# A change to a kernel

A Trainium2 kernel in raw Bass. Each change is traced through the code before it is run; then its result is given, and at the end why.

## The kernel

This version passes the check below. Parts that the changes do not touch are left out, as marked.

~~~python
from contextlib import ExitStack
import numpy as np
import concourse.bass as bass
from concourse import mybir
ALU = mybir.AluOpType
ACT = mybir.ActivationFunctionType
F32 = mybir.dt.float32
F32R = mybir.dt.float32r
BF16 = mybir.dt.bfloat16
I32 = mybir.dt.int32
U32 = mybir.dt.uint32
U8 = mybir.dt.uint8
AX_X = mybir.AxisListType.X
P = 128
# ... lines 15 to 22 left out
CLAMPED = "the tables are clamped to this range on the chip"
HEAD = 5
EPS = 1e-5
TWO_ONES = float(np.array([0x3F803F80], np.uint32).view(np.float32)[0])
class Tile:
    def __init__(self, i, c):
        self.i, self.c = i, c
    def n(self, plus=0):
        return self.c + plus if isinstance(self.i, int) else self.i * TURN + (self.c + plus)
    def laps(self, d, more=0):
        const = 16 * ((self.c + d) // 4 + more)
        return const if isinstance(self.i, int) else self.i * (4 * TURN) + const
    def since(self, first):
        return not isinstance(self.i, int) or self.c >= first
def build_program(nc, x, ctx_t, mask, gates, wq, wk, wv, w_router, fc1, fc2, gate_w, up_w, down_w, out):
    T, D = x.shape
# ... lines 39 to 45 stand in the diff
    R = T + P
    NULL_ROW = E * R
    NT = (2 * T + E * (P - 1)) // P
    NW = -(-NT // 8)
    ROW = D + 2
    CH = 4
    NCH = B // CH
    NJ = ISH // P
    xs = nc.dram_tensor("dispatched", (NULL_ROW + P, ROW), F32, kind="Internal").ap()
    ys = nc.dram_tensor("expert_rows", (2 * T, D), F32, kind="Internal").ap()
    x_view = x.rearrange("(b p) d -> p b d", p=P)
    out_view = out.rearrange("(b p) d -> p b d", p=P)
    y_view = ys.rearrange("(p b k) d -> p b k d", p=P, k=2)
    with ExitStack() as es:
        start = {}
        def sb(name, shape, dt=F32):
            start[name] = (nc.sbuf_base + 31) // 32 * 32
            return es.enter_context(nc.sbuf_tensor(name, shape, dt))
        def over(name, place, shape, words=0):
            return nc.alloc_sbuf_tensor_at(name, shape, F32R, offset=start[place] + 4 * words)
        def sem(name):
            return es.enter_context(nc.semaphore(name))
        row_s = sb("row_s", [P, 2, 4, ROW])
        ot_s = sb("ot_s", [P, HEADS * VW])
        att = sb("att", [P, D])
        past = sb("past", [1, NT, 8])
# ... lines 72 to 79 stand in the diff
        gate_s = sb("gate_s", [P, 2, ISH])
        up_s = sb("up_s", [P, 2, ISH])
# ... lines 82 to 88 stand in the diff
        q_rest, k_rest = work[:, 4 * D:6 * D], work[:, 6 * D:8 * D]
        q_pc = work[:, 8 * D:11 * D].bitcast(BF16).rearrange("p (s t) -> p s t", s=3)
        k_pc = work[:, 11 * D:14 * D].bitcast(BF16).rearrange("p (s t) -> p s t", s=3)
        stacks = sb("stacks", [P, 2, 2, HEADS, TG], BF16)
        q_st, k_st = stacks[:, 0], stacks[:, 1]
        v_s = sb("v_s", [P, 2, 2, VW * HEADS])
        probs = sb("probs", [P, 4, 8, P])
        hid_0 = sb("hid_0", [P, NJ, CH * P])
        sig_0 = sb("sig_0", [P, 2, CH * P])
        ident = sb("ident", [P, P])
        ident_b = sb("ident_b", [P, P], BF16)
        before = sb("before", [P, P], BF16)
        ones_b = sb("ones_b", [P, P], BF16)
        ones_r = sb("ones_r", [1, P])
        mask_u = sb("mask_u", [P, B // 4], U32)
        mask_f = sb("mask_f", [P, B])
# ... lines 105 to 168 left out
        fc2_hi, fc2_lo = over("fc2_hi", "probs", [P, 2 * E, D]), over("fc2_lo", "fc2_s", [P, 2 * E, D])
        gate_hi, gate_lo = over("gate_hi", "work", [P, 2, ISH]), over("gate_lo", "gate_s", [P, 2, ISH])
        up_hi, up_lo = over("up_hi", "work", [P, 2, ISH], 2 * ISH), over("up_lo", "up_s", [P, 2, ISH])
        down_hi, down_lo = over("down_hi", "work", [P, NJ, D], 4 * ISH), over("down_lo", "down_s", [P, NJ, D])
        xt_hi = over("xt_hi", "hid_0", [P, 4, CH * P])
        xt_lo = over("xt_lo", "xt_all", [P, 2, T])
# ... lines 175 to 177 left out
        o0 = 4 * D + 16
        hid_a = nc.alloc_sbuf_tensor_at("hid_a", [P, NJ, CH * P], F32, offset=start["work"] + 4 * o0)
        sig_a = nc.alloc_sbuf_tensor_at("sig_a", [P, CH * P], F32, offset=start["work"] + 4 * (o0 + NJ * CH * P))
        assert o0 + (NJ + 1) * CH * P <= 14 * D + 32
        assert start["ctx_s"] + 2 * 4 * 4 * ROW <= start["work"] + 4 * o0
        p_f = probs[:, :, :, :].rearrange("p a h t -> p (a h t)")
        y_in = [home[:, 8 * D * r:8 * D * (r + 1)].rearrange("p (t k d) -> p t k d", t=CH, k=2)
# ... lines 185 to 195 left out
        row_6 = nc.alloc_sbuf_tensor_at("row_6", [P, 4, ROW], F32, offset=start["ctx_s"])
        row_7 = nc.alloc_sbuf_tensor_at("row_7", [P, 4, ROW], F32, offset=start["ctx_s"] + 4 * 4 * ROW)
# ... lines 198 to 200 left out
        units = [(0, 1), (2, 3), (4, 5), (6,), (7,)]
        ended = {unit[-1]: u for u, unit in enumerate(units)}
# ... lines 203 to 205 left out
        y_out = v_s[:, :, :, :].rearrange("p a b c -> p (a b c)")[:, 0:4 * D].rearrange("p (r c) -> p r c", r=4)
        dst_u = slot_u[:, 0, :]
        ps = es.enter_context(nc.psum_tensor("ps", [P, 8, 512], F32))
# ... lines 209 to 211 left out
        ps_kq = ps[:, 5, :]
        ps_q0 = ps[:, 2, :]
        ps_v = ps[:, 6, :]
# ... lines 215 to 217 left out
        sums_0 = [ps[:, 5 + t // 2, D * (t % 2):D * (t % 2) + D] for t in range(CH)]
        sums = [ps[:, 4 + t, 0:D] for t in range(CH)]
        names = """x_in0 x_in1 x_rest ctx_in0 ctx_in1 wq_in wk_in wv_in kones_ok small_in wr_in ffn_in fc1_in fc2_in
            const_ok tanh_ok gates_done zero_row_ok v_ones_ok wr_ok
            ln1_var rs1_ok nm_ok xn_ok xnt_done xnt_ok k_done q_done v_done v_ok
# ... lines 223 to 234 left out
        S = {n: sem(n) for n in names}
# ... lines 236 to 240 left out
        wq_in, wk_in, wv_in, kones_ok = S["wq_in"], S["wk_in"], S["wv_in"], S["kones_ok"]
# ... lines 242 to 244 left out
        xn_ok, xnt_done, xnt_ok = S["xn_ok"], S["xnt_done"], S["xnt_ok"]
        k_done, q_done, v_done, v_ok = S["k_done"], S["q_done"], S["v_done"], S["v_ok"]
        k_ok, q_ok = [S["k1_ok"], S["k2_ok"], S["k3_ok"]], [S["q1_ok"], S["q2_ok"], S["q3_ok"]]
        kr_ok, qr_ok, nm_ok = S["kr_ok"], S["qr_ok"], S["nm_ok"]
        g0_done, u0_done, sig_taken, hid0_ok = S["g0_done"], S["u0_done"], S["sig_read"], S["hid0_ok"]
        ctx_in, qst, kst, rows_in, scat = two("ctx_in"), two("qst"), two("kst"), two("rows_in"), two("scat")
# ... lines 251 to 279 left out
        def live(g):
            return 0 <= g < G
# ... lines 282 to 292 left out
        def copied(taken, g):
            return 96 + 48 * (g // 2) if taken is kst else 96 * (g // 2 + 1)
        @block.sync
        def _(sp):
            sp.dma_start(x_all[:, 0:2, :], x_view[:, 0:2, :]).then_inc(x_in0, 16)
            def load_ctx(g):
                if g >= 2:
                    sp.wait_ge(k_done, g - 1)
                    sp.wait_ge(v_done, g - 1)
                sp.dma_start(ctx_s[:, g % 2], ctx_t[:, :, TG * g:TG * g + TG]).then_inc(ctx_in[g % 2], 16)
# ... lines 303 to 307 left out
            def stack_k(g, piece):
                sp.wait_ge(k_ok[piece], g + 1)
                for p, row in K_ROWS:
                    if p == piece and not (g >= 2 and p == 0):
                        sp.dma_start(k_st[row:PIECES * HD:PIECES, g % 2].rearrange("p h t -> p (h t)"),
                                     k_pc[:, p, :]).then_inc(kst[g % 2], 16)
            def stack_q(g, piece):
                sp.wait_ge(q_ok[piece], g + 1)
                for p, row in Q_ROWS:
                    if p == piece:
                        sp.dma_start(q_st[row:PIECES * HD:PIECES, g % 2].rearrange("p h t -> p (h t)"),
                                     q_pc[:, p, :]).then_inc(qst[g % 2], 16)
# ... lines 320 to 329 left out
            sp.dma_start(wv_s[:, :, :], wv).then_inc(wv_in, 16)
# ... lines 331 to 363 left out
            first = nc.values_load_multi_w_load_instructions(
# ... lines 365 to 380 left out
            expert_steps(sp, load_tile, lambda i, c, n: first if c == 0 else first_rows(i, c, n))
# ... lines 382 to 394 left out
        def _(pool):
# ... lines 396 to 408 left out
            nc.gpsimd.affine_select(out=tri_f[:, :, :], in_=tri_f[:, :, :], compare_op=ALU.is_ge, fill=0.0,
                                    base=0, pattern=[[1, 8], [-1, 8]], channel_multiplier=0).then_inc(const_ok, 1)
            nc.gpsimd.iota(e_i[:, :], pattern=[[1, 8]], base=0, channel_multiplier=0).then_inc(const_ok, 1)
            nc.gpsimd.iota(t_i[:, :], pattern=[[1, NT]], base=0, channel_multiplier=0).then_inc(const_ok, 1)
            nc.gpsimd.iota(bits[:, :], pattern=[[0, NW], [3, 8]], base=0, channel_multiplier=0).then_inc(const_ok, 1)
            nc.gpsimd.memset(eid_i[:, NT:8 * NW], 0).then_inc(const_ok, 1)
            nc.gpsimd.iota(dest_i[:, :], pattern=[[-4, 2], [-2, 2], [-1, 2]], base=2 * T,
                           channel_multiplier=-2 * B).then_inc(const_ok, 1)
            nc.gpsimd.memset(zrow[:, :], 0.0).then_inc(zero_row_ok, 1)
            pool.wait_ge(zero_row_ok, 1)
            nc.gpsimd.dma_start(xs[NULL_ROW:NULL_ROW + P, :], zrow[:, :]).then_inc(scat[1], 16)
            def power1(b0, b1, count):
                pool.wait_ge(ln1_var, count)
                nc.gpsimd.tensor_tensor(rs1[:, b0:b1], ve1[:, b0:b1], mhalf[:, b0:b1], ALU.pow).then_inc(rs1_ok, 1)
            def power2(g, j):
# ... lines 424 to 449 stand in the diff
                    for h in range(2):
                        pool.wait_ge(st_done[j][h], g - 1)
                for p, row in K_ROWS:
                    if p == 0:
                        nc.gpsimd.dma_start(k_st[row:PIECES * HD:PIECES, g % 2].rearrange("p h t -> p (h t)"),
                                            k_pc[:, p, :]).then_inc(khi[g % 2], 16)
            power1(0, 2, 1)
            power1(2, 4, 2)
# ... lines 458 to 483 stand in the diff
                r = t.c % 4
                tiles = held(pool, t.n(1))
                pool.wait_ge(pool_link, 5)
                pool.wait_ge(y_ok, tiles)
                pool.wait_ge(dst_ok, tiles)
                nc.gpsimd.indirect_dma_start(
                    ys, bass.IndirectOffsetOnAxis(dst_u[:, r:r + 1], 0), y_out[:, r, :], None,
                    bounds_check=2 * T - 1, oob_is_err=False).then_inc(ysc[r], 16)
                if isinstance(t.i, int) and t.c in (1, 3):
                    c = 2 + t.c // 2
                    tokens = slice(CH * P * c, CH * P * (c + 1))
                    pool.wait_ge(high_ok, c + 2)
                    low_half(xt_lo[:, :, tokens], xt_all[:, :, tokens], xt_hi[:, 2 * c - 4:2 * c - 2, :])
            for n, (low, w, high) in enumerate(((gate_lo, gate_s, gate_hi), (up_lo, up_s, up_hi),
                                                (down_lo, down_s, down_hi))):
# ... lines 499 to 506 left out
        def _(sa):
            sa.dma_start(wk_s[:, :, :, :], wk).then_inc(wk_in, 16)
# ... lines 509 to 512 left out
            def norm1(g):
                sa.wait_ge(nm_ok, min(g + 1, 3))
                if g:
                    sa.wait_ge(xnt_done, g)
                for j in range(2):
                    b = 2 * g + j
                    nc.scalar.activation(xn[:, j, :], x_all[:, b, :], ACT.Identity, bias=nm1[:, b:b + 1],
                                         scale=rm1[:, b:b + 1]).then_inc(xn_ok, 1)
            def first(g, done, taken, out, ready, whole=ps_kq):
                sa.wait_ge(done, g + 1)
                if g:
                    sa.wait_ge(taken[(g - 1) % 2], copied(taken, g - 1))
                if taken is kst and g >= 3:
                    sa.wait_ge(khi[(g - 1) % 2], 48 * ((g - 1) // 2))
                nc.scalar.activation(out[:, 0, :], whole, ACT.Copy).then_inc(ready, 1)
            def second(g, rest_ok, rest, out, ready):
                sa.wait_ge(rest_ok, g + 1)
                nc.scalar.activation(out[:, 1, :], rest, ACT.Copy).then_inc(ready, 1)
            def normed_t(g):
# ... lines 532 to 534 left out
                nc.scalar.activation(xn_t[:, :, :], ps_v.rearrange("p (k t) -> p k t", k=2),
                                     ACT.Copy).then_inc(xnt_ok, 1)
            def values_in(g):
                sa.wait_ge(v_done, g + 1)
# ... lines 539 to 545 left out
                nc.scalar.activation(dst, ps_v.rearrange("p (j h e) -> p j h e", j=2, h=HEADS), ACT.Copy,
                                     scale=tg[:, 0:1]).then_inc(v_ok, 1)
            def max_t(g, j):
                sa.wait_ge(maxt_done[j], g + 1)
                if g:
                    sa.wait_ge(rows_in[j], 16 * g)
                nc.scalar.activation(mx_t[:, j, :], ps_m, ACT.Copy).then_inc(maxt_ok[j], 1)
            def exp(g, j, h):
                sa.wait_ge(st_done[j][h], g + 1)
                if g:
                    sa.wait_ge(pv_done[j][h], g)
                nc.scalar.activation(probs[:, 2 * j + h], ps_t, ACT.Exp, scale=HD ** -0.5
                                     ).then_inc(probs_ok[j][h], 1)
# ... lines 559 to 565 left out
            def second_row(g, j):
                sa.wait_ge(xn2_ok[j], g + 1)
                nc.scalar.activation(rows_of[g][:, 2 * j + 1, 0:D], rows_of[g][:, 2 * j, 0:D],
                                     ACT.Copy).then_inc(dup_ok[j], 1)
            def tokens_t(g):
                sa.wait_ge(x2t_done, g + 1)
                nc.scalar.activation(xt_all[:, :, TG * g:TG * g + TG], ps_x, ACT.Copy).then_inc(xt_ok, 1)
            def second_score(g):
                if g not in ended:
                    return
                n = 2 * len(units[ended[g]])
# ... lines 577 to 591 left out
            norm1(0)
            normed_t(0)
            norm1(1)
            first(0, k_done, kst, k_pc, k_ok[0])
            second(0, kr_ok, k_rest, k_pc, k_ok[1])
            first(0, q_done, qst, q_pc, q_ok[0], ps_q0)
            second(0, qr_ok, q_rest, q_pc, q_ok[1])
            sa.wait_ge(q_ok[0], 1)
            for p, row in Q_ROWS:
                if p == 0:
                    sa.dma_start(q_st[row:PIECES * HD:PIECES, 0].rearrange("p h t -> p (h t)"),
                                 q_pc[:, p, :]).then_inc(qst[0], 16)
            values_in(0)
            normed_t(1)
            for s in range(2, G + 2):
                if live(s - 4):
                    exp(s - 4, 1, 1)
                if live(s - 5):
                    tokens_t(s - 5)
                if live(s - 2) and s > 2:
                    first(s - 2, q_done, qst, q_pc, q_ok[0])
                if live(s - 3):
                    max_t(s - 3, 0)
                if live(s - 2) and s > 2:
                    values_in(s - 2)
                    second(s - 2, qr_ok, q_rest, q_pc, q_ok[1])
                if live(s - 5):
                    second_row(s - 5, 0)
                if live(s - 1) and s > 2:
# ... lines 621 to 633 stand in the diff
                    tanh_0(0)
                if live(s - 1):
                    second(s - 1, kr_ok, k_rest, k_pc, k_ok[1])
                if live(s - 3):
                    heads_out(s - 3, 0)
                    exp(s - 3, 1, 0)
                if live(s - 5):
                    second_score(s - 5)
                    second_row(s - 5, 1)
                if live(s - 2):
                    load_experts(s - 2)
                if s in (2, 3, 4):
                    to, of = ((gate_s, gate_w), (up_s, up_w), (down_s, down_w))[s - 2]
                    sa.dma_start(to[:, :, :], of).then_inc(ffn_in, 16)
            def high_of_fc2(e):
                sa.wait_ge(fc2_in, 16 * E)
# ... lines 650 to 661 left out
            exp(g - 1, 1, 1)
            tokens_t(g - 2)
            max_t(g, 0)
# ... lines 665 to 667 left out
            max_t(g, 1)
            exp(g, 0, 0)
            second_row(g - 2, 1)
            exp(g, 0, 1)
# ... lines 672 to 674 left out
            exp(g, 1, 0)
            tokens_t(g - 1)
            exp(g, 1, 1)
# ... lines 678 to 719 left out
            def expert_y(t, d):
# ... lines 721 to 724 left out
                nc.scalar.activation(y_out[:, r, :], ps[:, 5 + r % 2, 0:D], ACT.Copy,
# ... lines 726 to 754 left out
        def _(ve):
# ... lines 756 to 778 left out
            def first_norm(b0, b1, count):
                ve.wait_ge(rs1_ok, count)
                link(nc.vector.tensor_tensor(rm1[:, b0:b1], rs1[:, b0:b1], mask_f[:, b0:b1], ALU.mult))
                nc.vector.scalar_tensor_tensor(nm1[:, b0:b1], mv1[:, b0:b1, 0], -1.0, rm1[:, b0:b1],
                                               ALU.mult, ALU.mult).then_inc(nm_ok, 1)
            def gated_0(j):
                ve.wait_ge(sig_ok, j + 1)
                nc.vector.scalar_tensor_tensor(sig_a[:, :], sig_a[:, :], 1.0, ps[:, BANKS_0[0], :], ALU.add, ALU.mult
                                               ).then_inc(sig_taken, 1)
            def times_0(j):
                ve.wait_ge(sig_taken, j + 1)
                ve.wait_ge(u0_done, j + 1)
                nc.vector.scalar_tensor_tensor(hid_a[:, j, :], sig_a[:, :], 0.5, ps[:, BANKS_0[1], :],
                                               ALU.mult, ALU.mult).then_inc(hid0_ok, 1)
            def rest(g, whole, high, low, last, out, ready):
                ve.wait_ge(high, g + 1)
# ... lines 795 to 800 stand in the diff
                    ve.wait_ge(pieces_ok[j], g)
                nc.vector.reduce_max(mx[:, j, 8 * h:8 * h + 8], ps_s, AX_X).then_inc(max_ok[j][h], 1)
            def pieces(g, j):
                ve.wait_ge(max_ok[j][0], g + 1)
                ve.wait_ge(max_ok[j][1], g + 1)
                if g:
                    ve.wait_ge(maxt_done[j], g)
                link(nc.vector.tensor_scalar(mx_pc[:, j, 0, :], mx[:, j, :], -1.0, None, ALU.mult))
                link(nc.vector.scalar_tensor_tensor(mx_rest[:, :], mx[:, j, :], -1.0, mx_pc[:, j, 0, :],
                                                    ALU.mult, ALU.subtract))
                link(nc.vector.tensor_copy(mx_pc[:, j, 1, :], mx_rest[:, :]))
                nc.vector.tensor_tensor(mx_pc[:, j, 2, :], mx_rest[:, :], mx_pc[:, j, 1, :],
                                        ALU.subtract).then_inc(pieces_ok[j], 1)
            atts = [att[:, :], att_1[:, :]]
            def attended(g, j):
                ve.wait_ge(ot_done[j], g + 1)
# ... lines 817 to 821 left out
            def residual(g, j):
                ve.wait_ge(o_read[j], g + 1)
                xb = x_all[:, 2 * g + j, :]
                link(nc.vector.tensor_tensor(xb, xb, atts[j], ALU.add))
                link(nc.vector.bn_stats(st2[:, :], xb))
                link(nc.vector.bn_aggr(mv2[:, g % 2, j, :], st2[:, :]))
                nc.vector.tensor_scalar(ve2[:, g % 2, j:j + 1], mv2[:, g % 2, j, 1:2], EPS, None, ALU.add
                                        ).then_inc(ln2_var[j], 1)
            def norm2(g, j):
                ve.wait_ge(rs2_ok[j], g + 1)
                if g == G - 2:
                    ve.wait_ge(v_done, G)
                    ve.wait_ge(q_ok[2], G)
                elif 4 <= g < G - 2:
                    ve.wait_ge(scat[0], 64 * 2)
                nc.vector.tensor_scalar(rows_of[g][:, 2 * j, 0:D], x_all[:, 2 * g + j, :], mv2[:, g % 2, j, 0:1],
                                        rs2[:, g % 2, j:j + 1], ALU.subtract, ALU.mult).then_inc(xn2_ok[j], 1)
            def logits(g):
                at = g - units[g // 2 if g < 6 else g - 3][0]
# ... lines 841 to 844 left out
            def choice(g):
                if g not in ended:
                    return
                n = 2 * len(units[ended[g]])
# ... lines 849 to 853 left out
                nc.vector.tensor_tensor(dif[:, 0:n, :], top[:, 0:n, 1:2], top[:, 0:n, 0:1], ALU.subtract
                                        ).then_inc(dif_ok, 1)
            def chosen(g):
                if g not in ended:
                    return
                n = 2 * len(units[ended[g]])
# ... lines 860 to 868 left out
            def places(g):
                if g not in ended:
                    return
                u, n = ended[g], 2 * len(units[ended[g]])
# ... lines 873 to 881 left out
                nc.vector.tensor_copy(slot_u[:, units[u][0]:g + 1, :].rearrange("p g m -> p (g m)"), slot_f[:, 0:2 * n]
# ... lines 883 to 886 left out
            def weights(g):
                if g not in ended:
                    return
                u, n = ended[g], 2 * len(units[ended[g]])
                ve.wait_ge(ex_ok, u + 1)
                link(nc.vector.tensor_scalar(den[:, 0:n, :], ex[:, 0:n, :], 1.0, None, ALU.add))
                link(nc.vector.reciprocal(sc1[:, 0:n, :], den[:, 0:n, :]))
                rows = rows_in_unit[u].rearrange("p (j k) c -> p j k c", k=2)
                link(nc.vector.tensor_scalar(rows[:, :, 0, D + 1:D + 2], sc1[:, 0:n, :], tg[:, 1:2], None, ALU.mult))
                nc.vector.tensor_tensor(rows[:, :, 1, D + 1:D + 2], rows[:, :, 0, D + 1:D + 2], ex[:, 0:n, :],
                                        ALU.mult).then_inc(dve_link, 1)
                links[0] += 1
                half = 4 * (u == len(units) - 1)
                nc.vector.tensor_copy(rows_in_unit[u][:, :, D], dest_f[:, half:half + 2 * n]).then_inc(w_ok, 1)
                ve.wait_ge(w_ok, u + 1)
                if n == 4:
                    link(nc.vector.tensor_scalar(dest_f[:, :], dest_f[:, :], -8.0, None, ALU.add))
            link(nc.vector.memset(v_s[:, :, :, :], 0.0))
            ones = v_s[:, :, :, :].rearrange("p a j (h e) -> p (a j h) e", e=VW)[:, :, HD:HD + 1]
            nc.vector.memset(ones, 1.0).then_inc(v_ones_ok, 1)
            ve.wait_ge(x_in0, 16)
            stats(0, 2)
            ve.wait_ge(small_in, 32)
            link(nc.vector.tensor_copy(mask_f[:, :], mask_u[:, :].bitcast(U8)))
            first_norm(0, 2, 1)
            ve.wait_ge(x_in1, 16)
            stats(2, 4)
# ... lines 914 to 919 stand in the diff
            first_norm(4, B, 3)
            ve.wait_ge(const_ok, 11)
            nc.vector.tensor_copy(e_f[:, :], e_i[:, :]).then_inc(dve_link, 1)
            nc.vector.tensor_copy(t_f[:, :], t_i[:, :]).then_inc(dve_link, 1)
            links[0] += 2
            link(nc.vector.tensor_copy(dest_f[:, :], dest_i[:, :]))
            link(nc.vector.tensor_scalar(er_f[:, :], e_f[:, :], float(R), None, ALU.mult))
            relink()
            for s in range(2, G + 2):
                if live(s - 2):
                    maxima(s - 2, 0, 0)
                if live(s - 5):
                    places(s - 5)
# ... lines 933 to 938 stand in the diff
                if live(s - 2):
                    maxima(s - 2, 0, 1)
                if live(s - 3):
                    attended(s - 3, 0)
                if live(s - 2):
                    pieces(s - 2, 0)
                if live(s - 3):
                    residual(s - 3, 0)
                if live(s - 2):
# ... lines 948 to 955 stand in the diff
                    maxima(s - 2, 1, 1)
                if live(s - 4):
# ... lines 958 to 963 stand in the diff
                    choice(s - 4)
# ... lines 965 to 974 stand in the diff
                    ve.wait_ge(down_done, c * CH + t + 1 if c >= 1 else (t | 1) + 1)
                    xb = x_all[:, at + t, :] if isinstance(at, int) else x_all[:, bass.ds(at + t, 1), :].rearrange(
                        "p a d -> p (a d)")
                    nc.vector.scalar_tensor_tensor(xb, banks[t], tg[:, 1:2], xb, ALU.mult, ALU.add
                                                   ).then_inc(base_ok, 1)
            def times(c, j):
                ve.wait_ge(sil_ok, j + 1)
                nc.vector.tensor_tensor(hid_1[:, j, :], ps[:, BANKS_1[j % 2][1], :], sil_sh[:, j % 2], ALU.mult
                                        ).then_inc(hid_ok, 1)
            def low_of_fc1(e):
                ve.wait_ge(fhi_ok, e + 1)
                nc.vector.tensor_tensor(fc1_lo[:, 2 * e:2 * e + 2, :], fc1_s[:, 2 * e:2 * e + 2, :],
                                        fc1_hi[:, 2 * e:2 * e + 2, :].bitcast(F32), ALU.subtract).then_inc(flo_ok, 1)
            def low_of_fc2(e):
                ve.wait_ge(f2hi_ok, e + 1)
                nc.vector.tensor_tensor(fc2_lo[:, 2 * e:2 * e + 2, :], fc2_s[:, 2 * e:2 * e + 2, :],
                                        fc2_hi[:, 2 * e:2 * e + 2, :].bitcast(F32), ALU.subtract).then_inc(f2lo_ok, 1)
            def table():
                ve.wait_ge(pos_done, len(units))
# ... lines 994 to 1024 left out
            weights(g - 2)
# ... lines 1026 to 1028 left out
            residual(g, 0)
# ... lines 1030 to 1032 left out
            residual(g, 1)
# ... lines 1034 to 1037 left out
            weights(g - 1)
# ... lines 1039 to 1044 left out
            weights(g)
# ... lines 1046 to 1061 left out
            def expert_rows(t, d):
# ... lines 1063 to 1066 left out
                nc.vector.tensor_tensor(xs_lo[:, par],
                                        ps[:, par, 0:2 * P].rearrange("p (k t) -> p k t", k=2),
                                        xs_hi[:, par].bitcast(F32), ALU.subtract).then_inc(xlo_ok, 1)
            def expert_dst(t, d):
# ... lines 1071 to 1074 left out
                nc.vector.tensor_copy(wt[:, r:r + 1], xs_in[:, r, D + 1:D + 2])
                nc.vector.tensor_scalar(dst_u[:, r:r + 1], xs_in[:, r, D:D + 1], -1.0, float(2 * T),
# ... lines 1077 to 1084 left out
            def expert_actt(t):
# ... lines 1086 to 1092 left out
                nc.vector.tensor_tensor(act_lo[:, par], whole, act_hi[:, par].bitcast(F32),
                                        ALU.subtract).then_inc(actt_ok, 1)
# ... lines 1095 to 1111 left out
            def low_of_hidden(c, j):
                ve.wait_ge(hhi_ok, (c - 2) * NJ + j + 1)
                nc.vector.tensor_tensor(hid_lo[:, j, :], sil_sh[:, j % 2], hid_hi[:, j, :].bitcast(F32),
                                        ALU.subtract).then_inc(hid_ok, 1)
# ... lines 1116 to 1131 left out
            add_expert(1, 1)
            product(3, 0)
            add_expert(2, 0)
            add_expert(2, 1)
            ve.wait_ge(y_added, 3)
            sum_and_add(2, 2 * CH, sums)
            low_of_hidden(3, 0)
            product(3, 1)
            low_of_hidden(3, 1)
            product(3, 2)
            add_expert(3, 0)
            low_of_hidden(3, 2)
            add_expert(3, 1)
            product(3, 3)
            low_of_hidden(3, 3)
            ve.wait_ge(y_added, NCH)
# ... lines 1148 to 1154 stand in the diff
                    pe.wait_ge(kr_ok, 1)
                else:
# ... lines 1157 to 1166 stand in the diff
                    pe.wait_ge(wq_in, 16)
                else:
                    pe.wait_ge(kr_ok, g + 1)
                whole = ps_kq if g else ps_q0
                for c in range(2):
                    for k in range(2):
                        last = nc.tensor.matmul(whole[:, TG * c:TG * c + TG], wq_s[:, k, c, :], xn_t[:, k, :],
                                                start=k == 0, stop=k == 1)
                last.then_inc(q_done, 1)
            def normed_t(g):
                if g:
                    pe.wait_ge(v_ok, g)
                pe.wait_ge(xn_ok, 2 * g + 2)
                for k in range(2):
                    for j in range(2):
                        at = TG * k + P * j
# ... lines 1183 to 1197 stand in the diff
                    pe.wait_ge(kst[g % 2], copied(kst, g))
                    if g >= 2:
                        pe.wait_ge(khi[g % 2], 48 * (g // 2))
                    if g:
                        pe.wait_ge(max_ok[1][1], g)
                elif h:
                    pe.wait_ge(max_ok[j][0], g + 1)
                else:
                    pe.wait_ge(max_ok[0][1], g + 1)
                for n in range(8):
                    at = (slice(0, PIECES * HD), g % 2, 8 * h + n, slice(P * j, P * j + P))
                    last = nc.tensor.matmul(ps_s[:, n, :], q_st[at], k_st[at], start=True, stop=True)
                last.then_inc(s_done[j][h], 1)
            def max_t(g, j):
                pe.wait_ge(pieces_ok[j], g + 1)
                if j:
                    pe.wait_ge(maxt_ok[0], g + 1)
                    if g >= 2:
                        pe.wait_ge(lg_read, g - 1)
                elif g == 0:
                    pe.wait_ge(tanh_ok, 1)
                else:
                    pe.wait_ge(maxt_ok[1], g)
                    if g >= 2:
                        pe.wait_ge(xt_ok, g - 1)
                nc.tensor.matmul(ps_m, mx_pc[:, j, :, :].rearrange("p c h -> p (c h)"), ident_b[:, :],
                                 is_transpose=True, start=True, stop=True).then_inc(maxt_done[j], 1)
# ... lines 1225 to 1261 left out
            def tokens_t(g):
# ... lines 1263 to 1267 left out
                if g >= 2:
                    pe.wait_ge(pos_read, g // 2 if g < G - 1 else len(units) - 1)
# ... lines 1270 to 1274 left out
            def router(g):
# ... lines 1276 to 1279 left out
                for j in range(2):
                    for k in range(2):
                        last = nc.tensor.matmul(ps_c[:, NV * j:NV * j + NV],
                                                xt_all[:, k, TG * g + P * j:TG * g + P * j + P], wr_s[:, k, :],
                                                start=k == 0, stop=k == 1)
                last.then_inc(router_done, 1)
            def positions(g):
                if g not in ended:
                    return
                u, n = ended[g], 2 * len(units[ended[g]])
# ... lines 1290 to 1330 left out
                if n % 4 == 3:
                    last.then_inc(gu_done, 1)
            def down_0(t):
                if t == 0:
                    pe.wait_ge(hid0_ok, NJ)
                for i in range(NJ):
                    last = nc.tensor.matmul(sums_0[t], hid_a[:, i, P * t:P * t + P], down_s[:, i, :],
                                            start=i == 0, stop=i == NJ - 1)
                last.then_inc(down_done, 1)
            pe.wait_ge(cum_ok, 1)
            def warm(count):
                for n in range(count):
                    nc.tensor.matmul(ps[:, 0, 0:P], ones_b[:, :], ones_b[:, :], start=True, stop=True)
            warm(56)
            pe.wait_ge(small_in, 32)
            pe.wait_ge(const_ok, 11)
# ... lines 1347 to 1358 stand in the diff
                if live(s - 1):
                    queries(s - 1)
                if live(s - 2):
                    scores(s - 2, 1, 0)
                    if s == G + 1:
                        shared_0(6)
                    max_t(s - 2, 0)
                if live(s - 3):
                    values(s - 3, 1, 0)
                    values(s - 3, 1, 1)
                if s == G + 1:
                    shared_0(7)
                if live(s - 2):
                    scores(s - 2, 1, 1)
                if live(s - 4):
# ... lines 1374 to 1380 stand in the diff
                    scores_t(s - 2, 0, 0)
                    if s == G:
                        shared_0(0)
# ... lines 1384 to 1392 stand in the diff
                if s == G + 1:
                    shared_0(9)
                    shared_0(10)
                if live(s - 2):
                    scores_t(s - 2, 0, 1)
                if live(s - 1):
                    scores(s - 1, 0, 0)
                if live(s - 4):
                    positions(s - 4)
                if live(s - 2):
                    values(s - 2, 0, 0)
                    values(s - 2, 0, 1)
                    if s == G + 1:
                        shared_0(11)
                    scores_t(s - 2, 1, 0)
                if live(s - 1):
# ... lines 1409 to 1466 left out
            def products(out, high, low, x_high, x_low, first, last):
                for n, (a, b) in enumerate(((high, x_high), (high, x_low), (low, x_high))):
                    ins = nc.tensor.matmul(out, a, b, start=first and n == 0, stop=last and n == 2)
# ... lines 1470 to 1513 left out
            def expert_y(t, d, e):
# ... lines 1515 to 1520 left out
                for k in range(2):
                    w_high = fc2_hi[:, bass.ds(e * 2 + k, 1), :].rearrange("p a n -> p (a n)")
                    w_low = fc2_lo[:, bass.ds(e * 2 + k, 1), :].rearrange("p a n -> p (a n)")
                    last = products(ps[:, 5 + par, 0:D], act_hi[:, par, k, :], act_lo[:, par, k, :], w_high, w_low,
# ... lines 1525 to 1542 left out
            expert_at(Tile(0, NT), -1)
            gate_up(2, 1)
            expert_y(Tile(0, NT), -1, expert(NT - 1))
            ahead = [(c, j) for c in range(2, NCH) for j in range(NJ)][2:] + [None, None]
            for c in range(2, NCH):
                for j in range(NJ):
                    following = ahead.pop(0)
                    if following:
                        gate_up(*following)
                    down(c, j)
def kernel(x, ctx_768, mask_BxS_bk0, g_xattn, g_ffn, L0_xattn_Wq, L0_xattn_Wkv, L0_ffn_w_router,
           L0_ffn_fc1_w, L0_ffn_fc2_w, L0_ffn_gate_w, L0_ffn_up_w, L0_ffn_down_w):
    import numpy as np
    import concourse.bacc as bacc
    from concourse.bass_utils import run_bass_kernel_spmd
    def tiles(w, p):
# ... lines 1559 to 1579 stand in the diff
        "gate_w": tiles(L0_ffn_gate_w, 128),
        "up_w": tiles(L0_ffn_up_w, 128),
        "down_w": tiles(L0_ffn_down_w, 128),
    }
    arrays = {f"in_{n}": np.ascontiguousarray(a) for n, a in arrays.items()}
    nc = bacc.Bacc("TRN2", target_bir_lowering=False, num_devices=1)
    args = [nc.dram_tensor(n, a.shape, mybir.dt.from_np(a.dtype), kind="ExternalInput").ap()
            for n, a in arrays.items()]
    out = nc.dram_tensor("out", (batch * seq, d), F32, kind="ExternalOutput").ap()
    build_program(nc, *args, out)
    r = run_bass_kernel_spmd(nc, [arrays], core_ids=[0])
    return r.results[0]["out"].reshape(batch, seq, d)
~~~

## The check

Each version is built for the chip and then run in the instruction-level simulator with its race detector on. The run must end, and the outputs must be finite and agree with the reference within bounds. A version can fail by a data race, a semaphore race, a deadlock, NaN or inf, wrong values, a read of memory that it has not written, or a refusal by the build. The simulator fills memory that was never written with NaN and refuses most reads of bytes that still belong to an earlier tile.

## Change 1, to the kernel above

~~~diff
--- before.py
+++ after.py
@@ -39,7 +39,7 @@
     B = T // P
     G = B // 2
     TG = 2 * P
-    KC = ctx_t.shape[0]
+    HK = P // 2
     E = w_router.shape[2]
     FI = fc1.shape[2] // 2
     ISH = gate_w.shape[2]
@@ -72,8 +72,8 @@
         past_j = sb("past_j", [1, NT, 8])
         wq_s = sb("wq_s", [P, 2, 2, P])
         att_1 = sb("att_1", [P, D])
-        wk_s = sb("wk_s", [KC, 2, 2, P])
-        wv_s = sb("wv_s", [KC, 2, D])
+        wk_s = sb("wk_s", [P, 2, 2, P])
+        wv_s = sb("wv_s", [P, 2, D])
         wr_s = sb("wr_s", [P, 2, NV])
         fc1_s = sb("fc1_s", [P, 2 * E, 2 * FI])
         fc2_s = sb("fc2_s", [P, 2 * E, D])
@@ -82,7 +82,7 @@
         down_s = sb("down_s", [P, NJ, D])
         x_all = sb("x_all", [P, B, D])
         xt_all = sb("xt_all", [P, 2, T])
-        ctx_s = sb("ctx_s", [KC, 2, 2, TG])
+        ctx_s = sb("ctx_s", [P, 2, 2, TG])
         work = sb("work", [P, 14 * D + 32])
         xn = work[:, 0:2 * D].rearrange("p (j d) -> p j d", j=2)
         xn_t = work[:, 2 * D:4 * D].rearrange("p (k t) -> p k t", k=2)
@@ -424,26 +424,17 @@
                 pool.wait_ge(ln2_var[j], g + 1)
                 nc.gpsimd.tensor_tensor(rs2[:, g % 2, j:j + 1], ve2[:, g % 2, j:j + 1], mhalf[:, 0:1],
                                         ALU.pow).then_inc(rs2_ok[j], 1)
-            def dispatch(g):
+            def dispatch(g, first, last):
                 u = g // 2 if g < 6 else g - 3
-                if g == units[u][0]:
+                if g == units[u][0] and first == 0:
                     pool.wait_ge(slots_ok, u + 1)
                     pool.wait_ge(w_ok, u + 1)
                     pool.wait_ge(dup_ok[0], units[u][-1] + 1)
                     pool.wait_ge(dup_ok[1], units[u][-1] + 1)
-                for m in range(4):
-                    if (g, m) == (G - 4, 1):
-                        power2(G - 1, 0)
-                    if (g, m) == (G - 3, 0):
-                        power2(G - 1, 1)
+                for m in range(first, last):
                     nc.gpsimd.indirect_dma_start(
                         xs, bass.IndirectOffsetOnAxis(slot_u[:, g, m:m + 1], 0), rows_of[g][:, m, :], None,
                         bounds_check=NULL_ROW + P - 1, oob_is_err=False).then_inc(scat[u == 1], 16)
-            def third(g, taken, rest, second, out, ready):
-                pool.wait_ge(second, g + 1)
-                if g:
-                    pool.wait_ge(taken[(g - 1) % 2], copied(taken, g - 1))
-                nc.gpsimd.tensor_tensor(out[:, 2, :], rest, out[:, 1, :], ALU.subtract).then_inc(ready, 1)
             def stack_k_high(g):
                 pool.wait_ge(k_ok[0], g + 1)
                 for j in range(2):
@@ -458,26 +449,28 @@
             pool.wait_ge(rs1_ok, 2)
             nc.gpsimd.memset(k_f[PIECES * HD:PIECES * HD + 3, :], TWO_ONES).then_inc(kones_ok, 1)
             pool.wait_ge(kones_ok, 1)
-            third(0, kst, k_rest, k_ok[1], k_pc, k_ok[2])
-            third(0, qst, q_rest, q_ok[1], q_pc, q_ok[2])
             power1(4, B, 3)
-            third(1, kst, k_rest, k_ok[1], k_pc, k_ok[2])
-            third(1, qst, q_rest, q_ok[1], q_pc, q_ok[2])
             for s in range(2, G + 2):
+                early = 2 if s % 2 else 1
                 if live(s - 3):
                     power2(s - 3, 0)
                 if live(s - 6):
-                    dispatch(s - 6)
+                    dispatch(s - 6, 0, early)
                 if live(s - 3):
                     power2(s - 3, 1)
+                if live(s - 6):
+                    dispatch(s - 6, early, 2 * early)
                 if live(s):
-                    third(s, kst, k_rest, k_ok[1], k_pc, k_ok[2])
                     stack_k_high(s)
-                    third(s, qst, q_rest, q_ok[1], q_pc, q_ok[2])
-            dispatch(G - 4)
-            dispatch(G - 3)
-            dispatch(G - 2)
-            dispatch(G - 1)
+                if live(s - 6):
+                    dispatch(s - 6, 2 * early, 4)
+            dispatch(G - 4, 0, 1)
+            power2(G - 1, 0)
+            dispatch(G - 4, 1, 4)
+            power2(G - 1, 1)
+            dispatch(G - 3, 0, 4)
+            dispatch(G - 2, 0, 4)
+            dispatch(G - 1, 0, 4)
             def low_half(low, w, high):
                 nc.gpsimd.tensor_tensor(low, w, high.bitcast(F32), ALU.subtract).then_inc(low_ok, 1)
             def scatter(t):
@@ -621,13 +614,13 @@
                     normed_t(s - 1)
                 if live(s - 4):
                     heads_out(s - 4, 1)
+                if live(s):
+                    norm1(s)
+                if live(s - 3):
+                    exp(s - 3, 0, 0)
+                    max_t(s - 3, 1)
                 if live(s - 1):
                     first(s - 1, k_done, kst, k_pc, k_ok[0])
-                if live(s - 3):
-                    max_t(s - 3, 1)
-                    exp(s - 3, 0, 0)
-                if live(s):
-                    norm1(s)
                 if live(s - 3):
                     exp(s - 3, 0, 1)
                 if s == G + 1:
@@ -795,6 +788,11 @@
                 if g:
                     ve.wait_ge(last, g)
                 nc.vector.tensor_tensor(out, whole, low[:, 0, :], ALU.subtract).then_inc(ready, 1)
+            def third(g, taken, rest, second, out, ready):
+                ve.wait_ge(second, g + 1)
+                if g:
+                    ve.wait_ge(taken[(g - 1) % 2], copied(taken, g - 1))
+                nc.vector.tensor_tensor(out[:, 2, :], rest, out[:, 1, :], ALU.subtract).then_inc(ready, 1)
             def maxima(g, j, h):
                 ve.wait_ge(s_done[j][h], g + 1)
                 if g:
@@ -914,6 +912,8 @@
             first_norm(2, 4, 2)
             rest(0, ps_kq, k_ok[0], k_pc, k_ok[2], k_rest, kr_ok)
             rest(0, ps_q0, q_ok[0], q_pc, q_ok[2], q_rest, qr_ok)
+            third(0, kst, k_rest, k_ok[1], k_pc, k_ok[2])
+            third(0, qst, q_rest, q_ok[1], q_pc, q_ok[2])
             ve.wait_ge(x_rest, 16)
             stats(4, B)
             rest(1, ps_kq, k_ok[0], k_pc, k_ok[2], k_rest, kr_ok)
@@ -933,6 +933,8 @@
                 if live(s - 4):
                     norm2(s - 4, 0)
                     norm2(s - 4, 1)
+                if live(s - 1):
+                    third(s - 1, kst, k_rest, k_ok[1], k_pc, k_ok[2])
                 if s == G + 1:
                     gated_0(0)
                     times_0(0)
@@ -948,8 +950,6 @@
                     maxima(s - 2, 1, 0)
                 if live(s - 1):
                     rest(s - 1, ps_kq, q_ok[0], q_pc, q_ok[2], q_rest, qr_ok)
-                if live(s - 5):
-                    weights(s - 5)
                 if s == G + 1:
                     gated_0(1)
                 if live(s - 2):
@@ -958,6 +958,10 @@
                     logits(s - 4)
                 if live(s - 2):
                     pieces(s - 2, 1)
+                if live(s - 1):
+                    third(s - 1, qst, q_rest, q_ok[1], q_pc, q_ok[2])
+                if live(s - 5):
+                    weights(s - 5)
                 if s == G + 1:
                     times_0(1)
                 if live(s - 4):
@@ -965,10 +969,10 @@
                     chosen(s - 4)
                 if live(s - 3):
                     attended(s - 3, 1)
+                if live(s - 3):
+                    residual(s - 3, 1)
                 if live(s):
                     rest(s, ps_kq, k_ok[0], k_pc, k_ok[2], k_rest, kr_ok)
-                if live(s - 3):
-                    residual(s - 3, 1)
                 relink()
             def sum_and_add(c, at, banks):
                 for t in range(CH):
@@ -1148,7 +1152,7 @@
             sum_and_add(3, 3 * CH, sums)
         @block.tensor
         def _(pe):
-            def keys(g):
+            def keys_main(g):
                 if g == 0:
                     pe.wait_ge(wk_in, 16)
                 elif g == 1:
@@ -1157,10 +1161,25 @@
                     pe.wait_ge(qr_ok, g)
                 pe.wait_ge(ctx_in[g % 2], 16 * (g // 2 + 1))
                 for c in range(2):
-                    for k in range(2):
-                        last = nc.tensor.matmul(ps_kq[:, TG * c:TG * c + TG], wk_s[:, k, c, :], ctx_s[:, g % 2, k, :],
-                                                start=k == 0, stop=k == 1)
-                last.then_inc(k_done, 1)
+                    nc.tensor.matmul(ps_kq[:, TG * c:TG * c + TG], wk_s[:, 0, c, :], ctx_s[:, g % 2, 0, :],
+                                     start=c == 0, stop=False)
+            def keys_rest(g, c):
+                last = nc.tensor.matmul(ps_kq[:, TG * c:TG * c + TG], wk_s[0:HK, 1, c, :], ctx_s[0:HK, g % 2, 1, :],
+                                        start=False, stop=c == 1)
+                if c:
+                    last.then_inc(k_done, 1)
+            def values_main(g):
+                if g == 0:
+                    pe.wait_ge(wv_in, 16)
+                pe.wait_ge(xnt_ok, g + 1)
+                for j in range(2):
+                    nc.tensor.matmul(ps_v[:, D * j:D * j + D], ctx_s[:, g % 2, 0, P * j:P * j + P], wv_s[:, 0, :],
+                                     start=j == 0, stop=False)
+            def values_rest(g, j):
+                last = nc.tensor.matmul(ps_v[:, D * j:D * j + D], ctx_s[HK:P, g % 2, 1, P * j:P * j + P],
+                                        wv_s[HK:P, 1, :], start=False, stop=j == 1)
+                if j:
+                    last.then_inc(v_done, 1)
             def queries(g):
                 pe.wait_ge(xnt_ok, g + 1)
                 if g == 0:
@@ -1183,15 +1202,6 @@
                         last = nc.tensor.matmul(ps_v[:, at:at + P], xn[:, j, P * k:P * k + P], ident[:, :],
                                                 is_transpose=True, start=True, stop=True)
                 last.then_inc(xnt_done, 1)
-            def values_proj(g):
-                if g == 0:
-                    pe.wait_ge(wv_in, 16)
-                pe.wait_ge(xnt_ok, g + 1)
-                for j in range(2):
-                    for k in range(2):
-                        last = nc.tensor.matmul(ps_v[:, D * j:D * j + D], ctx_s[:, g % 2, k, P * j:P * j + P],
-                                                wv_s[:, k, :], start=k == 0, stop=k == 1)
-                last.then_inc(v_done, 1)
             def scores(g, j, h):
                 if (j, h) == (0, 0):
                     pe.wait_ge(qst[g % 2], 96 * (g // 2 + 1))
@@ -1347,12 +1357,19 @@
             nc.tensor.matmul(ps_c[:, 0:2], ones_r[:, :], gate_r[:, :], start=True, stop=True).then_inc(gates_done, 1)
             warm(24)
             normed_t(0)
-            keys(0)
+            keys_main(0)
+            for c in range(2):
+                keys_rest(0, c)
             queries(0)
-            keys(1)
-            values_proj(0)
+            keys_main(1)
+            values_main(0)
+            for c in range(2):
+                keys_rest(1, c)
+                values_rest(0, c)
             normed_t(1)
-            values_proj(1)
+            values_main(1)
+            for j in range(2):
+                values_rest(1, j)
             scores(0, 0, 0)
             scores(0, 0, 1)
             for s in range(2, G + 2):
@@ -1374,7 +1391,7 @@
                     router(s - 4)
                 if live(s):
                     normed_t(s)
-                    keys(s)
+                    keys_main(s)
                 if live(s - 3):
                     values_t(s - 3, 1)
                 if live(s - 2):
@@ -1384,9 +1401,14 @@
                         shared_0(1)
                     if s == G + 1:
                         shared_0(8)
+                if live(s):
+                    values_main(s)
+                if live(s - 2):
                     max_t(s - 2, 1)
                 if live(s):
-                    values_proj(s)
+                    for c in range(2):
+                        keys_rest(s, c)
+                        values_rest(s, c)
                 if s == G:
                     shared_0(2)
                     shared_0(3)
@@ -1559,21 +1581,22 @@
         w = np.asarray(w)
         w = w.reshape(*w.shape[:-2], w.shape[-2] // p, p, w.shape[-1])
         return np.moveaxis(w, -2, 0)
+    def with_rest_twice(a):
+        return np.stack([a[:128], np.concatenate([a[128:], a[128:]])], axis=1)
     x = np.asarray(x)
     ctx_768 = np.asarray(ctx_768)
     batch, seq, d = x.shape
     cy = ctx_768.shape[2]
-    kc = cy // 2
     w_q, w_kv = np.asarray(L0_xattn_Wq), np.asarray(L0_xattn_Wkv)
     fc1, fc2 = tiles(L0_ffn_fc1_w, 128), tiles(L0_ffn_fc2_w, 128)
     arrays = {
         "x": x.reshape(batch * seq, d),
-        "ctx_t": ctx_768.reshape(batch * seq, 2, kc).transpose(2, 1, 0),
+        "ctx_t": with_rest_twice(ctx_768.reshape(batch * seq, cy).T),
         "mask": np.ascontiguousarray(np.asarray(mask_BxS_bk0).T).view(np.uint32),
         "gates": np.stack([np.asarray(g_xattn), np.asarray(g_ffn)], axis=1),
         "wq": w_q.reshape(8, 2, 16, 2, 128).transpose(4, 3, 1, 2, 0).reshape(128, 2, 2, 128),
-        "wk": w_kv[:d].reshape(8, 2, 16, 2, kc).transpose(4, 3, 1, 2, 0).reshape(kc, 2, 2, 128),
-        "wv": w_kv[d:].reshape(d, 2, kc).transpose(2, 1, 0),
+        "wk": with_rest_twice(w_kv[:d].reshape(8, 2, 16, cy).transpose(3, 1, 2, 0).reshape(cy, 2, 128)),
+        "wv": with_rest_twice(w_kv[d:].T),
         "w_router": tiles(L0_ffn_w_router, 128),
         "fc1": fc1.reshape(128, -1, fc1.shape[-1]),
         "fc2": fc2.reshape(128, -1, fc2.shape[-1]),
~~~

### Trace

1. Hunks in order.
   - `HK = P // 2` replaces `KC`.
   - `wk_s`, `wv_s`, `ctx_s` grow from KC to P partitions, with the same bytes per partition.
   - Pool: `dispatch` takes a range, `third` is removed, and `power2(G-1, ...)` moves to the tail.
   - ScalarE loop: `norm1(s)`, `exp(s-3,0,0)`, `max_t(s-3,1)` now precede `first(s-1, k_done, ...)`.
   - VectorE: `third` is added, with calls for g=0 in the prologue and s-1 in the loop. `weights` moves later, and `residual(s-3,1)` moves before `rest(s, k)`.
   - TensorE: `keys` and `values_proj` split into main and rest parts on `ps_kq` (bank 5) and `ps_v` (bank 6).
   - Host: `with_rest_twice` builds `ctx_t`, `wk`, `wv`.

2. Shapes. `with_rest_twice` stacks rows 0..127 with the remaining rows twice. This fits if cy = 192, where the old KC is 96. The K of the products is 128 plus 64: keys read rest copy 0:64, values read copy 64:128. Each contraction index is counted once. The definition of cy's size is not printed, but HK = 64 needs 192, and stacking would fail on the host otherwise. Old and new index orders of `wk` (c, then 128 columns) agree after the transpose: (cy, 2, 8, 16) reshaped to (cy, 2, 128).

3. Are the written-bits right in bank 5? `keys_main` has `start=c == 0`, which clears the whole bank's bits on all four quadrants and writes columns 0..255. The c=1 product without start finds clear bits on 256..511 and overwrites. `keys_rest` then adds to both halves. Bank 6 works the same with j. The PSUM page of the Trainium skill describes exactly this idiom: first flag only on the first matmul of the bank, with later groups in disjoint columns. `keys_rest` (rows 0:64) and `values_rest` (rows 64:128) may overlap in the array, but they write banks 5 and 6, so no two row tiles meet in one bank.

4. Does anything clear bank 5 or 6 between main and rest? In a middle trip, s=5, the interval holds `values_t(2,1)`, `scores_t`, `values_main(5)`, `max_t(3,1)`. The definitions of `ps_m` and `ps_t` are left out. The waits of `max_t` on `maxt_ok`, `xt_ok`, `lg_read` and `tanh_ok` tie `ps_m` to the tokens and router outputs rather than to `ps_kq` or `ps_v`. `shared_0` runs only at s >= G there, when `live(s)` is false. No clearing write is visible.

5. Reuse of `ctx_s` by `row_6`, `row_7`: `norm2(G-2)` waits `v_done, G` and `q_ok[2], G`. `v_done` now comes from `values_rest(g,1)`, issued after `keys_rest(g,1)`, and matmuls complete in program order, so both readers of `ctx_s` are finished. `q_rest` readers are covered by `q_ok[2]`.

6. VectorE prologue with g=0. `rest(0,k)` needs `k_ok[0]` 1, `rest(0,q)` needs `q_ok[0]` 1, `third(0,k)` needs `k_ok[1]` 1, `third(0,q)` needs `q_ok[1]` 1. ScalarE issues `first(0,k)`, `second(0,k)`, `first(0,q)`, `second(0,q)` before the loop, and each waits only on `k_done`, `kr_ok`, `q_done`, `qr_ok` for count 1. This stretch completes.

7. VectorE prologue after that, in program order:
   - `stats(4, B)`
   - `rest(1, ps_kq, k_ok[0], ...)`, whose first line is `ve.wait_ge(high, g + 1)`, so it wants `k_ok[0]` >= 2
   - `first_norm(4, B, 3)`, which makes the third `nm_ok` increment

   The calls `first_norm(0,2,1)` and `first_norm(2,4,2)` give `nm_ok` = 2. The third comes only behind `rest(1)`.

8. Who raises `k_ok[0]` to 2? Only `first(1, k_done, kst, k_pc, k_ok[0])` on ScalarE. The ScalarE prologue issues only `first(0, ...)` for keys, so the second is in the loop at s=2 as `first(s - 1, ...)`.

9. ScalarE at s=2, by hand. `live(-2)`, `live(-3)`, `live(-1)` are false, and the blocks with `s > 2` are skipped. `if live(s): norm1(s)` is now first, and `live(2)` holds since G = 8 by the units list. `norm1(2)` begins `sa.wait_ge(nm_ok, min(g + 1, 3))`, which is 3. `exp(-1,...)` and `max_t(-1,1)` are not live. Only then comes `first(1, k_done, ...)`. Before the change `first(1)` stood ahead of `norm1(2)`, so `k_ok[0]` reached 2 first.

10. Can the cycle be broken elsewhere? ScalarE holds at `nm_ok >= 3` with the value 2. VectorE holds at `k_ok[0] >= 2` with the value 1. `first_norm(4,B,3)` also needs `rs1_ok` 3 from Pool's `power1(4, B, 3)`. Pool can supply that after `stats(4,B)`, but this does not help because VectorE has not reached the call. ScalarE and VectorE sequencers take their own instructions in order, so neither later increment is issued. The printed lines show no other increment of `nm_ok` or `k_ok[0]`; the left-out lines cannot hold a further `first` for g=1 without altering the copy counts. The cycle is closed on every schedule.

11. Steady-state loop, briefly. `third(s-1,k)` at VectorE trip s needs ScalarE `second(s-1,k)` of trip s, which rests on `kr_ok` from VectorE trip s-1. `third(s-1,q)` needs ScalarE `second(s-1,q)` of trip s+1, which rests on `rest(s-1,q)` and `pieces(s-2,0)`, both earlier in VectorE trip s. Pool's `dispatch(s-6)` waits on `weights(s-5)` in VectorE trip s, and nothing ahead of it there needs that Pool trip. SP's stacking order is left out. No second cycle appears.

12. Weighing. Operand shapes, written-bits and `ctx_s` reuse hold up in the printed lines. The swap of `norm1(s)` ahead of `first(s-1)` meets `rest(1)` standing ahead of `first_norm(4, B, 3)`. VectorE and ScalarE are then expected to wait on each other at s=2, before any output is written. The forecast is a deadlock.

Verdict before the run: it deadlocks (chance of passing: 3 in 100).

### Result

The version deadlocked.

~~~text
DeadlockException: Deadlock detected!
simulate(): machine quiescent with 21 timeline(s) still parked — deadlock:
  Core 0: ACT waits for DVE, DVE waits for ACT.
  The program has branches, so an instruction said to be still to come may never run.
  Core 0: ACT is stuck at I-1005 (EventSemaphore, just before kernel.py:512): nm_ok (Sem122) is 2 and must be >= 3. DVE I-1760 (TensorScalarPtr, kernel.py:775) would add 1, but comes 3 instructions after I-1755, where DVE is stuck.
  Core 0: DVE is stuck at I-1755 (EventSemaphore, just before kernel.py:790): k1_ok (Sem130) is 1 and must be >= 2. ACT I-1010 (A
~~~

## Trying a fix

Steps 7 to 10 found this fault. ACT stands at `nm_ok` 2, wanting 3: `norm1(2)`, now ahead of `first(1)`. DVE stands at `k1_ok` 1, wanting 2: `rest(1)`, ahead of `first_norm(4, B, 3)`. The message is cut inside DVE's entry. Reordering VectorE keeps the change's ScalarE order.

~~~diff
--- before.py
+++ after.py
@@ -917,6 +917,6 @@
             ve.wait_ge(x_rest, 16)
             stats(4, B)
+            first_norm(4, B, 3)
             rest(1, ps_kq, k_ok[0], k_pc, k_ok[2], k_rest, kr_ok)
-            first_norm(4, B, 3)
             ve.wait_ge(const_ok, 11)
             nc.vector.tensor_copy(e_f[:, :], e_i[:, :]).then_inc(dve_link, 1)
~~~

`first_norm(4, B, 3)` needs only `stats(4, B)` and Pool's `power1(4, B, 3)`, neither of which needs `rest(1)`. `nm_ok` reaches 3, `norm1(2)` finds `xnt_done` 2, and `first(1)` raises `k_ok[0]` to 2. All counts stay the same. The risk is a race or a later cycle that the early stop hid, likely in aliases or stacking order in left-out lines; the printed loop order shows none, so passing is more likely than not. Chance of passing: 77 in 100.

The patched version passed the check.

The pass confirms that the swap frees both engines and that no further fault shows in the simulator; the patched version was not run on a chip. It cures the fault and keeps the change's ScalarE order. It gives up the overlap of `rest(1)` with Pool's `power1(4, B, 3)`, which now lies between `stats(4, B)` and `rest(1)`. Issuing `norm1(2)` behind `first(1)` on ScalarE would be another place to mend.

## Why change 1 failed

Two waits on different in-order engines close a cycle when each one's missing increment stands behind the other. The original kernel had the same waits, but `first(s - 1, k_done, ...)` came before `norm1(s)`, and that order alone protected the prologue.

The rule comes from the code and the message; the Trainium skill's page on debugging hangs adds that an unsatisfiable set of semaphore waits hangs a kernel. A chip would hang as well (not run).

The trace in hindsight. The forecast was right, and for the real cause. Steps 7 to 10 decided it, and their chain of waits holds. Step 2 has a slip: `transpose(3, 1, 2, 0)` of the (8, 2, 16, cy) array gives (cy, 2, 16, 8), not (cy, 2, 8, 16). The old form ends in the same (16, 8) order, so its conclusion that the orders agree stands. Step 1's "moves to the tail" is loose: both `power2(G - 1, ...)` calls already ran in the tail, inside `dispatch(G - 4)` and `dispatch(G - 3)`, and keep their place in the order. Step 10's remark that left-out lines "cannot hold a further `first` for g=1" was a guess; the message bears it out by giving `k1_ok` as 1. Step 2 inferred cy = 192, and step 4 rested on the unprinted `ps_m` and `ps_t`. The patched version keeps the split projections, the doubled rest rows and `third` on VectorE, so its pass settles those doubts in the simulator, including step 11's finding of no second cycle.

To carry over. When a call is moved ahead of another on one in-order engine, list the increments its waits need, and check that none of them stands, directly or through further waits on other engines, behind a wait for a call that was overtaken. Do this for the prologue and the first trip as well as for a middle trip.
